# A change to a kernel

A Trainium2 kernel in raw Bass. Each change is traced through the code before it is run; then its result is given, and at the end why.

## The inputs

From the reference program:

~~~python
kernel_name = 'mk_audio_tower_d2_tok_audfeat512_r4_b373bf'
~~~

The reference program's inputs, by name, type and shape:

~~~text
x: float32 [64, 256, 80]
L0_tok_W: float32 [128, 400]
L0_tok_b: float32 [128]
L0_tok_gamma: float32 [128]
L0_tok_beta: float32 [128]
L0_attn_ocr_context: int32 [4, 512]
L0_attn_Wq: float32 [128, 128]
L0_attn_bq: float32 [128]
L0_attn_Wk: float32 [128, 128]
L0_attn_bk: float32 [128]
L0_attn_Wv: float32 [128, 128]
L0_attn_bv: float32 [128]
L0_attn_Wo: float32 [128, 128]
L0_attn_bo: float32 [128]
L0_attn_ocr_bias: float32 [128]
L0_ffn_Wr: float32 [8, 128]
L0_ffn_br: float32 [8]
L0_ffn_W1: float32 [8, 128, 256]
L0_ffn_b1: float32 [8, 256]
L0_ffn_W2: float32 [8, 256, 128]
L0_ffn_b2: float32 [8, 128]
L1_attn_W_q: float32 [128, 128]
L1_attn_W_k: float32 [128, 128]
L1_attn_W_v: float32 [512, 128]
L1_attn_W_out: float32 [128, 512]
L1_ffn_ln_g: float32 [128]
L1_ffn_ln_b: float32 [128]
L1_ffn_Wq: float32 [128, 128]
L1_ffn_Wk: float32 [128, 128]
L1_ffn_Wv: float32 [128, 128]
L1_ffn_Wo: float32 [128, 128]
L1_ffn_qn_g: float32 [64]
L1_ffn_kn_g: float32 [64]
L1_ffn_gate_W: float32 [128, 8]
L1_ffn_gate_b: float32 [8]
L1_ffn_W1: float32 [8, 128, 512]
L1_ffn_b1: float32 [8, 512]
L1_ffn_W2: float32 [8, 512, 128]
L1_ffn_b2: float32 [8, 128]
~~~

## The kernel

This version passes the check below. Parts that the changes do not touch are left out, as marked.

~~~python
from contextlib import ExitStack, contextmanager
import numpy as np
import concourse.bass as bass
from concourse import mybir
ALU = mybir.AluOpType
ACT = mybir.ActivationFunctionType
AX = mybir.AxisListType
F32 = mybir.dt.float32
F16 = mybir.dt.float16
BATCH, LENGTH, CHANNELS = 64, 256, 80
TAPS = 5
SEQ = LENGTH - TAPS + 1
D = 128
TILE = SEQ // 2
TILES = 4
TOK = TILES * TILE
PAIRS = BATCH // 2
HEADS, HEAD = 8, 16
GROUPS = HEADS // 2
LIN_VALUE = 64
HEADS2, HEAD2 = 2, 64
EXPERTS = 8
# ... lines 23 to 29 stand in the diff
          ("wq1", D), ("wk1", D), ("wv1", HEADS * LIN_VALUE), ("wo1", HEADS * LIN_VALUE),
          ("wqkv2", 3 * D), ("wo2", D), ("gate0", EXPERTS), ("gate1", EXPERTS),
          ("up0", EXPERTS * CHUNKS0 * 128), ("down0", EXPERTS * CHUNKS0 * D),
          ("up1", EXPERTS * CHUNKS1 * 128), ("down1", EXPERTS * CHUNKS1 * D)]
# ... lines 34 to 60 left out
class Counter:
    def __init__(self, engine, name):
        self.engine, self.round, self.multiples = engine, None, {}
        self.value = engine.alloc_register(name)
    @contextmanager
    def loop(self, rounds):
        with self.engine.Fori(0, rounds) as k:
            self.round, self.multiples = k, {}
            yield Count(1, 0)
            self.round = None
# ... lines 71 to 93 left out
def chunks_before(kind, p):
    first, second = (before_first, before_second)[kind](p)
    return (first + second) * EXPERTS, first * (EXPERTS * CHUNKS0) + second * (EXPERTS * CHUNKS1)
def halves_before(kind, p):
# ... lines 98 to 110 stand in the diff
    return [(kind, p, c) for c in range(EXPERTS * (CHUNKS0, CHUNKS1)[kind])]
def mixture(hidden, output, first, second):
    for a, b in zip(first, second, strict=True):
        if a:
            hidden(*a)
        yield
# ... lines 117 to 154 stand in the diff
    with ExitStack() as ctx:
        def sb(name, shape, dt=F32):
            return ctx.enter_context(nc.sbuf_tensor(name, shape, dt))
        def sem(name):
            return ctx.enter_context(nc.semaphore(name))
# ... lines 160 to 172 left out
        causal = sb("causal", [128, 3, TILE])
        causal_add = sb("causal_add", [128, 3, TILE])
        earlier = sb("earlier", [128, EXPERTS, EXPERTS])
# ... lines 176 to 178 left out
        bn_part = sb("bn_part", [128, PAIRS * 6])
        bn = sb("bn", [128, 2])
        bn_var = sb("bn_var", [128, 1])
# ... lines 182 to 187 stand in the diff
        h_of = (h0, h2)
        xf_hi = sb("xf_hi", [128, 2, 512], F16)
        xf_lo = sb("xf_lo", [128, 2, 512], F16)
        gates = sb("gates", [128, 2, TILES, EXPERTS])
# ... lines 192 to 203 left out
        q16 = [sb(f"q_spread{i}", [128, GROUPS, TOK], F16) for i in range(2)]
        k16 = [sb(f"k_spread{i}", [128, GROUPS, TOK], F16) for i in range(2)]
        pt = [sb("pt0", [128, 8, TOK]), sb("pt1", [128, 4, TOK])]
# ... lines 207 to 219 left out
        v1 = sb("v1", [128, TILES, HEADS, LIN_VALUE + 1])
        o1 = sb("o1", [128, TILES, HEADS, LIN_VALUE])
# ... lines 222 to 229 left out
        pa0 = ctx.enter_context(nc.psum_tensor("pa0", [128, 3, 512], F32))
        pa1 = ctx.enter_context(nc.psum_tensor("pa1", [128, 2, 512], F32))
# ... lines 232 to 237 left out
        over = ts[0][:, 0:256].rearrange("p (t a b) -> p t a b", t=TILES, a=EXPERTS)
        same = ts[0][:, 256:512].rearrange("p (t a b) -> p t a b", t=TILES, a=EXPERTS)
# ... lines 240 to 247 left out
        def W(name, first, width, rows_=128):
            c = COL[name] + first
            return w_hi[0:rows_, c:c + width], w_lo[0:rows_, c:c + width]
        def cols(t):
            return slice(t * TILE, (t + 1) * TILE)
        def by_tile(bank):
            return bank[0:TILE].rearrange("p (t d) -> p t d", t=TILES)
        def head_rows(hd):
            return slice(64 * (hd % 2), 64 * (hd % 2) + 64)
# ... lines 257 to 266 left out
        both = ("ln_stats ln_aggr var_ready rstd_ready xn_ready turned hi_ready lo_ready q_proj k_proj spread "
                "q_spread k_spread logit_ready l_biased l_max l_shifted l_exp l_sum l_rec gate_ready "
                "gate_turned gate_t_ready bias2_ready h_biased")
        S0 = {name: sem(name + "_0") for name in both.split()}
        S1 = {name: sem(name + "_1") for name in both.split()}
        SS = (S0, S1)
        for name in ("z_ready z_turned h_ready v_proj qk_hi_ready qk_lo_ready v_ready s_raw s_max max_turned "
# ... lines 274 to 280 stand in the diff
            S1[name] = sem(name)
        F = {name: sem(name) for name in "pre_ready hid_ready hid_hi_done hid_used gated".split()}
# ... lines 283 to 286 left out
        def _(sp):
# ... lines 288 to 297 left out
            def load_x(k, u):
                sp.wait_ge(T["x_turned"], n(k * 2 + u - 1))
                src = x_dram[bass.ds(n.index(k * 4 + 2 * u), 2)].rearrange("b (w l) c -> l b w c", w=2)
                dst = x_in[u][:, 0:TILES * CHANNELS].rearrange("p (b w c) -> p b w c", b=2, w=2)
# ... lines 302 to 317 left out
            def load_y(p):
                sp.wait_ge(S0["z_ready"], n(p))
                sp.dma_start(y_in[:], y_dram[n.index(p)]).then_inc(y_loaded, 16)
            def store_out(p):
                experts_before, _ = chunks_before(1, p)
                sp.wait_ge(F["gated"], n(experts_before + EXPERTS))
                dst = out_dram[bass.ds(n.index(p * 2), 2)].rearrange("b (t q) d -> q b t d", t=2)
                src = h2[0:TILE].rearrange("p (b t) d -> p b t d", b=2)
                for b in range(2):
                    sp.dma_start(dst[:, b], src[:, b]).then_inc(out_sent, 16)
# ... lines 328 to 337 stand in the diff
        def _(pool):
# ... lines 339 to 342 left out
            steps = [0]
# ... lines 344 to 374 left out
            def norm(a, count):
# ... lines 376 to 391 stand in the diff
                    for i in (2 * g, 2 * g + 1):
                        pool.wait_ge(S0["p_exp"], n(p * 16 + i + 1))
                        strip = pt[0][0:TILE, i % 8, :]
                        strip = bass.AP(strip.tensor, strip.offset, [list(strip.ap[0]), [SEQ + TILE - BAND, 2],
                                                                     [1, BAND_WIDTH]])
                        nc.gpsimd.tensor_tensor(strip, strip, band[0:TILE], ALU.mult).then_inc(S0["p_band"], 1)
                    yield
                for _ in range(5):
                    yield
                norm(0, p * 2 + 1)
                for _ in range(10):
                    yield
            def linear_and_causal_attention(p):
                pool.wait_ge(S1["h_biased"], n(p))
                first, _ = chunks_before(0, p)
# ... lines 407 to 409 left out
                nc.gpsimd.tensor_copy(h1[0:TILE], h0[0:TILE]).then_inc(S1["carried"], 1)
# ... lines 411 to 413 left out
                counted = n(p)
# ... lines 415 to 421 stand in the diff
                    yield
# ... lines 423 to 431 left out
            def hidden(kind, p, c):
                _, before = chunks_before(kind, p)
                if c % 2 == 1 or POOL_EVEN:
                    pool.wait_ge(F["hid_hi_done"], n(before + c + 1))
                    nc.gpsimd.tensor_tensor(hid_lo[:, c % 8], hid[:, c % HIDS], hid_hi[:, c % 8],
# ... lines 437 to 443 stand in the diff
            act.wait_ge(started, 1)
            for i in range(PIECES):
                act.wait_ge(w_loaded[i], 16)
                nc.scalar.copy(w_hi[:, i * PIECE:(i + 1) * PIECE], staging[i % 2]).then_inc(w_hi_done, 1)
# ... lines 448 to 473 left out
            def spread_keys(a, p):
                for g in range(GROUPS):
                    bank = (GROUPS + g) % (3, 2)[a]
                    act.wait_ge(SS[a]["spread"], n(p * 8 + GROUPS + g + 1))
# ... lines 478 to 481 left out
                nc.scalar.activation(lge[a][0:TILE], lg[a][0:TILE], ACT.Exp).then_inc(SS[a]["l_exp"], 1)
# ... lines 483 to 496 stand in the diff
                yield
                act.wait_ge(S0["q_proj"], n(p + 1))
                nc.scalar.activation(qk_hi[0][:, 0], pa0[:, 0, 0:TOK], ACT.Identity,
                                     bias=q_bias[:, 0:1]).then_inc(S0["qk_hi_ready"], 1)
                act.wait_ge(S0["k_proj"], n(p + 1))
                nc.scalar.activation(qk_hi[0][:, 1], pa0[:, 2, 0:TOK], ACT.Identity,
                                     bias=vec[:, V_BK:V_BK + 1]).then_inc(S0["qk_hi_ready"], 1)
                yield
# ... lines 505 to 519 stand in the diff
                yield
                for _ in range(3):
# ... lines 522 to 532 left out
            def linear_and_causal_attention(p):
# ... lines 534 to 539 left out
                nc.scalar.activation(fs1[:, 0, 0:TOK], pa1[:, 0, 0:TOK], ACT.Exp).then_inc(S1["el_exp"], 1)
# ... lines 541 to 550 stand in the diff
                                       ).then_inc(S1["v1_ready"], 1)
# ... lines 552 to 558 stand in the diff
                    yield
                for _ in range(3):
# ... lines 561 to 563 left out
                for i in range(TILES):
                    act.wait_ge(S1["qkv_proj"], n(p * 4 + i + 1))
                    nc.scalar.copy(qkv[0:TILE, i], pa1[0:TILE, i % 2, 0:3 * D]).then_inc(S1["qkv_ready"], 1)
# ... lines 567 to 574 left out
                for i in range(4):
                    b, hd = i // 2, i % 2
# ... lines 577 to 602 left out
            def hidden(kind, p, c):
                _, before = chunks_before(kind, p)
                half = halves_before(kind, p)
                bias = (V_B0, V_B1)[kind] + c
                func = (ACT.Gelu, ACT.Gelu_apprx_tanh)[kind]
                act.wait_ge(F["pre_ready"], n(before + c + 1))
                act.wait_ge(hid_lo_done[c % 2], n(half + (c - HIDS) // 2 + 1))
                nc.scalar.activation(hid[:, c % HIDS], pf[:, c % 2, 0:TOK], func,
# ... lines 611 to 617 stand in the diff
            dve.wait_ge(started, 1)
# ... lines 619 to 657 left out
            def norm_stats(a, count, h, twice=False):
                S = SS[a]
                for i in range(TILES):
                    last = nc.vector.bn_stats(st[a][0:TILE, i], h[0:TILE, i])
                last.then_inc(S["ln_stats"], 1)
                counted = n(count + 1)
                dve.wait_ge(started, 1)
                dve.wait_ge(S["ln_stats"], counted)
                for i in range(TILES):
                    last = nc.vector.bn_aggr(mv[a][0:TILE, i], st[a][0:TILE, i])
                last.then_inc(S["ln_aggr"], 1)
                dve.wait_ge(S["ln_aggr"], n(count + 1))
                scale, shift = (1.0 + EPS, EPS * EPS) if twice else (1.0, EPS)
                nc.vector.tensor_scalar(ve[a][0:TILE], mv[a][0:TILE, :, 1], scale, shift, ALU.mult,
                                        ALU.add).then_inc(S["var_ready"], 1)
            def norm_apply(a, count, h, t):
                S = SS[a]
                dve.wait_ge(S["rstd_ready"], n(count + 1))
                dve.wait_ge(S["turned"], n(t))
                for i in range(TILES):
                    last = nc.vector.tensor_scalar(xn[a][0:TILE, i], h[0:TILE, i], mv[a][0:TILE, i, 0:1],
                                                   rstd[a][0:TILE, i:i + 1], ALU.subtract, ALU.mult)
                last.then_inc(S["xn_ready"], 1)
# ... lines 681 to 687 left out
            def wide(ap):
                return ap.unsqueeze(2).to_broadcast([TILE, TILES, EXPERTS])
            def gate_logits(a, p):
                S = SS[a]
                dve.wait_ge(S["logit_ready"], n(p + 1))
                first = (R_G0, R_G1)[a]
# ... lines 694 to 701 left out
            def gate_softmax(a, p):
                S = SS[a]
# ... lines 704 to 708 left out
                done = S["gate_ready"] if a else S["probs"]
                nc.vector.tensor_tensor(gates[0:TILE, 1] if a else lg[0][0:TILE], lge[a][0:TILE],
                                        wide(lmax[a][0:TILE]), ALU.mult).then_inc(done, 1)
            def gate_top2(p):
# ... lines 713 to 723 left out
                nc.vector.tensor_tensor(over[0:TILE], over[0:TILE], same[0:TILE], ALU.add).then_inc(S0["ranks4"], 1)
                dve.wait_ge(S0["ranks4"], n(p + 1))
                nc.vector.tensor_reduce(lge[0][0:TILE], over[0:TILE], AX.X, ALU.add).then_inc(S0["ranks5"], 1)
# ... lines 727 to 729 left out
            def add_bias2(a, p, h_in, h_out):
# ... lines 731 to 737 stand in the diff
                                        bn_shift[:, 0:1], ALU.mult, ALU.subtract).then_inc(S0["z_ready"], 1)
                yield
# ... lines 740 to 748 stand in the diff
                dve.wait_ge(S0["qk_hi_ready"], n(p * 2 + 1))
                nc.vector.scalar_tensor_tensor(qk_lo[0][:, 0], pa0[:, 0, 0:TOK], q_bias[:, 0:1], qk_hi[0][:, 0],
                                               ALU.add, ALU.subtract).then_inc(S0["qk_lo_ready"], 1)
                dve.wait_ge(S0["qk_hi_ready"], n(p * 2 + 2))
                nc.vector.scalar_tensor_tensor(qk_lo[0][:, 1], pa0[:, 2, 0:TOK], vec[:, V_BK:V_BK + 1],
                                               qk_hi[0][:, 1], ALU.add, ALU.subtract).then_inc(S0["qk_lo_ready"], 1)
                dve.wait_ge(S0["v_proj"], n(p + 1))
                bv = rows[0:TILE, R_BV:R_BV + D].rearrange("p (h d) -> p h d", h=HEADS)
                for i in range(TILES):
                    last = nc.vector.tensor_tensor(v0[0:TILE, i, :, 0:HEAD],
                                                   pa0[0:TILE, 1, i * D:(i + 1) * D].rearrange(
                                                       "p (h d) -> p h d", h=HEADS), bv, ALU.add)
                last.then_inc(S0["v_ready"], 1)
                yield
# ... lines 763 to 768 stand in the diff
                    b, hd = i // HEADS, i % HEADS
                    dve.wait_ge(S0["s_raw"], n(p * 16 + i + 1))
                    nc.vector.tensor_reduce(minus_max[0:TILE, 2 * b:2 * b + 2, hd // 2, 64 * (hd % 2) + 48],
                                            pa0[0:TILE, i % 3, 0:TOK].rearrange("p (t k) -> p t k", t=2),
# ... lines 773 to 780 left out
                def divide(b):
                    dve.wait_ge(S0["pv_done"], n(p * 16 + 8 * b + 8))
                    o = pa0[0:TILE, 2, 0:2 * HEADS * (HEAD + 1)].rearrange("p (t d) -> p t d", d=HEAD + 1)
                    nc.vector.reciprocal(rec[0:TILE, b], o[:, :, HEAD]).then_inc(S0["o_rec"], 1)
                    dve.wait_ge(S0["o_rec"], n(p * 2 + b + 1))
                    nc.vector.tensor_tensor(
                        xn[0][0:TILE, 2 * b:2 * b + 2].rearrange("p t (h d) -> p (t h) d", d=HEAD), o[:, :, 0:HEAD],
                        rec[0:TILE, b].unsqueeze(2).to_broadcast([TILE, 16, HEAD]), ALU.mult
                    ).then_inc(S0["o_ready"], 1)
# ... lines 790 to 798 left out
                yield
# ... lines 800 to 810 stand in the diff
                gate_logits(0, p)
# ... lines 812 to 814 left out
                yield
# ... lines 816 to 822 stand in the diff
                first, _ = chunks_before(0, p)
                dve.wait_ge(F["gated"], n(first + EXPERTS))
                norm_stats(1, p * 2, h0)
                yield
# ... lines 827 to 833 stand in the diff
                    c = p * 2 + j + 1
                    dve.wait_ge(S1["el_exp"], n(c))
                    nc.vector.tensor_scalar(ts[1][:, 0:TOK], fs1[:, j, 0:TOK], 1.0, None, ALU.min
                                            ).then_inc(S1["el_min"], 1)
                    dve.wait_ge(S1["el_min"], n(c))
                    nc.vector.scalar_tensor_tensor(fs1[:, j, 0:TOK], pa1[:, j, 0:TOK], 0.0, ts[1][:, 0:TOK],
                                                   ALU.max, ALU.add).then_inc(S1["el_map"], 1)
                    dve.wait_ge(S1["el_map"], n(c))
                    nc.vector.tensor_copy(qk_hi[1][:, j], fs1[:, j, 0:TOK]).then_inc(S1["el_hi"], 1)
# ... lines 843 to 857 stand in the diff
                                            bank[:, :, :, LIN_VALUE], 1e-6, None, ALU.max).then_inc(S1["den_done"], 1)
                    dve.wait_ge(S1["den_done"], n(p * 8 + g8 + 1))
                    nc.vector.reciprocal(inv_den[0:TILE, g8 % 2], den[0:TILE, g8 % 2]).then_inc(S1["den_rec"], 1)
# ... lines 861 to 878 stand in the diff
                    yield
                yield
                dve.wait_ge(S1["wo1_ready"], n(p + 1))
                dve.wait_ge(S1["carried"], n(p + 1))
                nc.vector.tensor_tensor(h1[0:TILE], by_tile(pa1[:, 0]), h1[0:TILE], ALU.add).then_inc(S1["h_lin"], 1)
# ... lines 884 to 952 left out
            def hidden(kind, p, c):
                _, before = chunks_before(kind, p)
# ... lines 955 to 961 left out
            def output(kind, p, j):
                experts_before, before = chunks_before(kind, p)
# ... lines 964 to 966 left out
                if m == per - 1:
                    dve.wait_ge(F["hid_used"], n(before + (e + 1) * per))
                    if e == 0:
                        dve.wait_ge(SS[kind]["h_biased"], n(p + 1))
                    dve.wait_ge(F["gated"], n(experts_before + e))
                    for i in range(TILES):
                        last = nc.vector.scalar_tensor_tensor(
# ... lines 974 to 980 stand in the diff
            def mm3(out, a, b, start=True, stop=True, skip=False):
# ... lines 982 to 1055 left out
            def gate_bias2(a, p):
                pe.wait_ge(SS[a]["gate_t_ready"], n(p + 1))
                for i in range(TILES):
# ... lines 1059 to 1065 stand in the diff
                pe.wait_ge(S0["z_ready"], n(p + 1))
                pe.wait_ge(S0["h_biased"], n(p))
                for i in range(TILES):
                    last = nc.tensor.transpose(pa0[0:TILE, 0, i * D:(i + 1) * D], z[:, cols(i)], ident[:])
# ... lines 1070 to 1086 left out
                pe.wait_ge(S0["v_ready"], n(p + 1))
                spread_queries(0, p)
# ... lines 1089 to 1094 stand in the diff
                        yield
                    b, hd = i // HEADS, i % HEADS
# ... lines 1097 to 1114 left out
                def scores(i):
                    b, hd = i // HEADS, i % HEADS
# ... lines 1117 to 1124 left out
                def values(i):
                    b, hd = i // HEADS, i % HEADS
# ... lines 1127 to 1129 left out
                    for j in range(2):
                        first = (j * HEADS + hd) * (HEAD + 1)
# ... lines 1132 to 1172 left out
            def linear_and_causal_attention(p):
                yield
                yield
                pe.wait_ge(S1["xn_ready"], n(p * 2 + 1))
                pe.wait_ge(S1["h_biased"], n(p))
# ... lines 1178 to 1180 left out
                xt = (xt_hi[1][:], xt_lo[1][:])
                mm3(pa1[:, 0, 0:TOK], W("wq1", 0, D), xt).then_inc(S1["q_proj"], 1)
# ... lines 1183 to 1191 stand in the diff
                            pe.wait_ge(S1["v1_ready"], n(p * 4 + i - 1))
# ... lines 1193 to 1199 stand in the diff
                spread_queries(1, p)
                yield
# ... lines 1202 to 1232 stand in the diff
                    if c < 4:
                        if c == 0:
                            pe.wait_ge(S1["o1_norm"], n(p * 8 + 8))
# ... lines 1236 to 1268 left out
                for i in range(4):
                    b, hd = i // 2, i % 2
# ... lines 1271 to 1281 left out
                for i in range(5):
# ... lines 1283 to 1290 left out
                    if i >= 1:
                        j = i - 1
                        b, hd = j // 2, j % 2
                        pe.wait_ge(S1["p2t_ready"], n(p * 4 + j + 1))
                        for qt, blocks in ((0, ((0, 0),)), (1, ((0, 1), (1, 2)))):
                            first = ((2 * b + qt) * HEADS2 + hd) * HEAD2
# ... lines 1297 to 1320 left out
            def hidden(kind, p, c):
                _, before = chunks_before(kind, p)
# ... lines 1323 to 1325 left out
            def output(kind, p, j):
                experts_before, before = chunks_before(kind, p)
                half = halves_before(kind, p)
                per = (CHUNKS0, CHUNKS1)[kind]
                e, m = j // per, j % per
                pe.wait_ge(F["hid_hi_done"], n(before + j + 1))
                pe.wait_ge(hid_lo_done[j % 2], n(half + j // 2 + 1))
                if m == 0:
                    pe.wait_ge(F["gated"], n(experts_before + e))
                for i in range(TILES):
                    last = mm3(pf[0:TILE, 2, i * D:(i + 1) * D],
                               (hid_hi[:, j % 8, cols(i)], hid_lo[:, j % 8, cols(i)]),
# ... lines 1338 to 1344 stand in the diff
    from concourse import mybir as _mybir
# ... lines 1346 to 1355 left out
    weights = {
# ... lines 1357 to 1365 left out
    columns = [a["L0_tok_b"], a["L0_tok_gamma"], a["L0_tok_beta"], a["L0_attn_bq"], a["L0_attn_ocr_bias"],
               a["L0_attn_bk"], a["L1_ffn_ln_g"], a["L1_ffn_ln_b"], _np.tile(a["L1_ffn_qn_g"], HEADS2),
               _np.tile(a["L1_ffn_kn_g"], HEADS2), *a["L0_ffn_b1"].reshape(-1, 128), *a["L1_ffn_b1"].reshape(-1, 128)]
# ... lines 1369 to 1377 left out
    args = [nc.dram_tensor(name, v.shape, _mybir.dt.from_np(v.dtype), kind="ExternalInput").ap()
            for name, v in arrays.items()]
    args.append(nc.dram_tensor("out", (BATCH, SEQ, D), F32, kind="ExternalOutput").ap())
    program(nc, *args)
    return _run(nc, [arrays], core_ids=[0]).results[0]["out"]
~~~

## The check

Each version is built for the chip and then run in the instruction-level simulator with its race detector on. The run must end, and the outputs must be finite and agree with the reference within bounds. A version can fail by a data race, a semaphore race, a deadlock, NaN or inf, wrong values, a read of memory that it has not written, or a refusal by the build. The simulator fills memory that was never written with NaN and refuses most reads of bytes that still belong to an earlier tile. The race detector takes semaphore waits and drains, with what follows from them, as order. Queue order serves between TensorE's matmuls and transposes, except in the row-tile case below; on another engine it does not order a compute instruction's write after an earlier compute instruction's read, whatever the distance. It also counts as data races, when nothing orders them, two engines on one PSUM bank and 32-partition quadrant, reads included; two matmuls from different row tiles of one tiling mode into one bank and quadrant; and two Pool instructions in which different Q7 cores both read or both write the same 16 partitions, the cores being counted from each operand's start partition. A wait on an engine's compute instruction covers its earlier compute instructions. Most reads of SBUF or PSUM bytes last written under another tensor's name are refused, padding included.

## Change 1, to the kernel above

~~~diff
--- before.py
+++ after.py
@@ -23,7 +23,7 @@
 CHUNKS0, CHUNKS1 = 2, 4
 EPS = 1e-5
 BAND, BAND_WIDTH = 5, 131
-POOL_EVEN = False
+POOL_EVEN = True
 HIDS = 2
 LAG = 4
 WIDTHS = [("tok", TAPS * D), ("wq0", D), ("wk0", D), ("wv0", D), ("wo0", D),
@@ -98,13 +98,19 @@
     first, second = (before_first, before_second)[kind](p)
     return first * (EXPERTS * CHUNKS0 // 2) + second * (EXPERTS * CHUNKS1 // 2)
 SLOTS = 2 * EXPERTS * (CHUNKS0 + CHUNKS1)
-A0_STEPS, A1_STEPS = 41, 53
-A0_OVER, A1_OVER = 66, 93
+QK_STEPS, A0_STEPS, A1_STEPS = 9, 32, 49
+def spread(begin, over, *paces):
+    weights = [weight for steps, weight in paces for _ in range(steps)]
+    return [begin + sum(weights[:i]) * over // sum(weights) for i in range(len(weights))]
+QK_AT = spread(66, 30, (9, 4))
+A0_AT = spread(0, 66, (9, 4), (11, 4), (12, 4))
+A1_AT = spread(0, 94, (9, 4), (13, 4), (7, 4), (7, 4), (6, 4), (7, 4))
+assert (len(QK_AT), len(A0_AT), len(A1_AT)) == (QK_STEPS, A0_STEPS, A1_STEPS)
 def weave(slots, *parts):
     done = [0] * len(parts)
     for i in range(slots):
-        for j, (steps, over, part) in enumerate(parts):
-            while done[j] < steps and done[j] * over < (i + 1) * steps:
+        for j, (at, part) in enumerate(parts):
+            while done[j] < len(at) and at[done[j]] <= i:
                 next(part)
                 done[j] += 1
 def chunks_of(kind, p):
@@ -117,38 +123,47 @@
         if b:
             output(*b)
         yield
-def run_rounds(first_attention, second_attention, hidden, output, n):
-    def body(r, second_mixture, following):
-        linear, later = second_attention(r), [None] * LAG
-        if second_mixture and following:
-            mixtures = mixture(hidden, output, chunks_of(1, r - 1)[LAG:] + chunks_of(0, r + 1) + chunks_of(1, r)[:LAG],
-                               chunks_of(1, r - 1) + chunks_of(0, r + 1))
-            weave(SLOTS, (SLOTS, SLOTS, mixtures), (A1_STEPS, A1_OVER, linear),
-                  (A0_STEPS, A0_OVER, first_attention(r + 1)))
-        elif following:
-            share = A1_STEPS // 2
-            weave(A0_STEPS, (share, A0_STEPS, linear), (A0_STEPS, A0_STEPS, first_attention(r + 1)))
-            slots = 2 * (EXPERTS * CHUNKS0 + LAG)
-            mixtures = mixture(hidden, output, chunks_of(0, r + 1) + chunks_of(1, r)[:LAG],
-                               later + chunks_of(0, r + 1))
-            weave(slots, (slots, slots, mixtures), (A1_STEPS - share, slots - 6, linear))
-        else:
-            slots = 2 * EXPERTS * CHUNKS1
-            mixtures = mixture(hidden, output, chunks_of(1, r - 1)[LAG:] + later, chunks_of(1, r - 1))
-            weave(slots, (slots, slots, mixtures), (A1_STEPS - 3, slots, linear))
-            for _ in linear:
-                pass
+def run_rounds(queries_and_keys, first_attention, second_attention, hidden, output, n):
+    later = [None] * LAG
+    def body(r, start_next):
+        mixtures = mixture(hidden, output, chunks_of(1, r - 1)[LAG:] + chunks_of(0, r + 1) + chunks_of(1, r)[:LAG],
+                           chunks_of(1, r - 1) + chunks_of(0, r + 1))
+        parts = [(range(SLOTS), mixtures), (A0_AT, first_attention(r + 1)), (A1_AT, second_attention(r))]
+        if start_next:
+            parts.append((QK_AT, queries_and_keys(r + 2)))
+        weave(SLOTS, *parts)
+    def first_body():
+        linear = second_attention(0)
+        share = A0_STEPS // 2
+        weave(A0_STEPS, (range(share, A0_STEPS), linear), (range(A0_STEPS), first_attention(1)))
+        slots = 2 * (EXPERTS * CHUNKS0 + LAG)
+        mixtures = mixture(hidden, output, chunks_of(0, 1) + chunks_of(1, 0)[:LAG], later + chunks_of(0, 1))
+        weave(slots, (range(slots), mixtures), (spread(0, slots - 6, (A1_STEPS - share, 1)), linear),
+              (spread(0, slots, (QK_STEPS, 1)), queries_and_keys(2)))
+    def last_body():
+        r = PAIRS - 1
+        linear = second_attention(r)
+        slots = 2 * EXPERTS * CHUNKS1
+        mixtures = mixture(hidden, output, chunks_of(1, r - 1)[LAG:] + later, chunks_of(1, r - 1))
+        weave(slots, (range(slots), mixtures), (spread(0, slots, (A1_STEPS - 3, 1)), linear))
+        for _ in linear:
+            pass
     def alone(kind, p):
-        chunks, later = chunks_of(kind, p), [None] * LAG
-        for _ in mixture(hidden, output, chunks + later, later + chunks):
+        chunks = chunks_of(kind, p)
+        slots = 2 * (len(chunks) + LAG)
+        parts = [(range(slots), mixture(hidden, output, chunks + later, later + chunks))]
+        if kind == 0:
+            parts.append((spread(0, slots, (QK_STEPS, 1)), queries_and_keys(p + 1)))
+        weave(slots, *parts)
+    for part in (queries_and_keys(0), first_attention(0)):
+        for _ in part:
             pass
-    for _ in first_attention(0):
-        pass
     alone(0, 0)
-    body(0, False, True)
-    with n.loop(PAIRS - 2) as k:
-        body(k + 1, True, True)
-    body(PAIRS - 1, True, False)
+    first_body()
+    with n.loop(PAIRS - 3) as k:
+        body(k + 1, True)
+    body(PAIRS - 2, False)
+    last_body()
     alone(1, PAIRS - 1)
 def program(nc, x_dram, w_dram, vec_dram, row_dram, b2_dram, out_dram):
     y_dram = nc.dram_tensor("y_scratch", (PAIRS, 128, TOK), F32, kind="Internal").ap()
@@ -182,6 +197,7 @@
         bn_rstd = sb("bn_rstd", [128, 1])
         bn_scale = sb("bn_scale", [128, 1])
         bn_shift = sb("bn_shift", [128, 1])
+        ha = sb("ha", [128, TILES, D])
         h0 = sb("h0", [128, TILES, D])
         h1 = sb("h1", [128, TILES, D])
         h2 = sb("h2", [128, TILES, D])
@@ -274,7 +290,7 @@
                      "q_shifted st_ready p_exp p_band pv_done o_rec o_ready wo_ready h_bo h_attn probs "
                      "ranks1 ranks2 ranks3 ranks4 ranks5").split():
             S0[name] = sem(name)
-        for name in ("carried el_exp el_min el_map el_hi el_lo v1_ones v1_proj v1_ready at_raw at_ready av_done "
+        for name in ("carried el_exp el_min el_map el_hi el_lo v1_ones v1_proj v1_ready at_raw at_ready off_ready av_done "
                      "den_done den_rec o1_norm wo1_ready h_lin aff_ready qkv_proj qkv_ready sq_ready ss_sum "
                      "ss_ready rn_ready qkn_ready qk2_turned q2_ready k2_ready s2_raw s2_masked s2_max p2_ready "
                      "p2_turned p2t_ready pv2_done rs_rec o2_ready y_proj y_hi y_lo").split():
@@ -328,10 +344,11 @@
             load_y(0)
             load_y(1)
             load_y(2)
-            with n.loop(PAIRS - 3) as k:
+            load_y(3)
+            with n.loop(PAIRS - 4) as k:
                 store_out(k)
-                load_y(k + 3)
-            for p in range(PAIRS - 3, PAIRS):
+                load_y(k + 4)
+            for p in range(PAIRS - 4, PAIRS):
                 store_out(p)
             sp.wait_ge(out_sent, 32 * PAIRS)
         @block.gpsimd
@@ -376,16 +393,17 @@
                 pool.wait_ge(SS[a]["var_ready"], n(count + 1))
                 nc.gpsimd.tensor_tensor(rstd[a][0:TILE], ve[a][0:TILE], minus_half[0:TILE, 0:TILES],
                                         ALU.pow).then_inc(SS[a]["rstd_ready"], 1)
-            def softmax_attention(p):
+            def softmax_queries_and_keys(p):
                 yield
                 yield
                 yield
                 norm(0, p * 2)
                 for _ in range(6):
                     yield
+            def softmax_attention(p):
                 pool.wait_ge(S0["xn_ready"], n(p * 2 + 1))
                 bo = rows[0:TILE, R_BO:R_BO + D].unsqueeze(1).to_broadcast([TILE, TILES, D])
-                nc.gpsimd.tensor_tensor(h0[0:TILE], h0[0:TILE], bo, ALU.add).then_inc(S0["h_bo"], 1)
+                nc.gpsimd.tensor_tensor(ha[0:TILE], ha[0:TILE], bo, ALU.add).then_inc(S0["h_bo"], 1)
                 for _ in range(9):
                     yield
                 for g in range(8):
@@ -415,7 +433,7 @@
                 pool.wait_ge(started, 1)
                 pool.wait_ge(S1["h_biased"], counted)
                 nc.gpsimd.memset(v1[0:TILE, :, :, LIN_VALUE:LIN_VALUE + 1], 1.0).then_inc(S1["v1_ones"], 1)
-                for _ in range(29):
+                for _ in range(25):
                     yield
                 norm(1, p * 2 + 1)
                 for _ in range(4):
@@ -437,7 +455,7 @@
                                             ALU.subtract).then_inc(hid_lo_done[c % 2], 1)
             def output(kind, p, j):
                 pass
-            run_rounds(softmax_attention, linear_and_causal_attention, hidden, output, n)
+            run_rounds(softmax_queries_and_keys, softmax_attention, linear_and_causal_attention, hidden, output, n)
         @block.scalar
         def _(act):
             n = Counter(act, "wait_act")
@@ -483,14 +501,13 @@
             def gate(a, p):
                 act.wait_ge(SS[a]["gate_turned"], n(p + 1))
                 nc.scalar.copy(gate_t[a][:], pa[a][0:EXPERTS, GATES_T[a], 0:TOK]).then_inc(SS[a]["gate_t_ready"], 1)
-            def softmax_attention(p):
+            def softmax_queries_and_keys(p):
                 yield
                 yield
                 yield
                 act.wait_ge(S0["z_turned"], n(p + 1))
-                act.wait_ge(S1["carried"], n(p))
-                act.wait_ge(S1["xn_ready"], n(p * 2 - 1))
-                nc.scalar.copy(h0[0:TILE], by_tile(pa0[:, 0])).then_inc(S0["h_ready"], 1)
+                act.wait_ge(S0["h_biased"], n(p))
+                nc.scalar.copy(ha[0:TILE], by_tile(pa0[:, 0])).then_inc(S0["h_ready"], 1)
                 yield
                 yield
                 high(0, p * 3, xt_hi[0][:])
@@ -505,15 +522,17 @@
                 yield
                 spread_keys(0, p)
                 yield
+            def softmax_attention(p):
                 for _ in range(9):
                     yield
-                for g in range(8):
-                    for i in (2 * g, 2 * g + 1):
+                for g in range(4):
+                    for i in range(4 * g, 4 * g + 4):
                         act.wait_ge(S0["st_ready"], n(p * 16 + i + 1))
                         act.wait_ge(S0["pv_done"], n(p * 16 + i - 7))
                         nc.scalar.activation(pt[0][0:TILE, i % 8], pa0[0:TILE, i % 2, 0:TOK], ACT.Exp,
                                              scale=HEAD ** -0.5).then_inc(S0["p_exp"], 1)
                     yield
+                    yield
                 for _ in range(3):
                     yield
                 high(0, p * 3 + 1, ot_hi[0][:, 0])
@@ -541,10 +560,9 @@
                 act.wait_ge(S1["k_proj"], n(p + 1))
                 nc.scalar.activation(fs1[:, 1, 0:TOK], pa1[:, 1, 0:TOK], ACT.Exp).then_inc(S1["el_exp"], 1)
                 yield
-                yield
-                for half in range(2):
+                for tiles in ((0,), (1, 2), (3,)):
                     act.wait_ge(S1["v1_ones"], n(p + 1))
-                    for i in (2 * half, 2 * half + 1):
+                    for i in tiles:
                         act.wait_ge(S1["v1_proj"], n(p * 4 + i + 1))
                         nc.scalar.copy(v1[0:TILE, i, :, 0:LIN_VALUE],
                                        pa1[0:TILE, i % 2].rearrange("p (h d) -> p h d", h=HEADS)
@@ -552,7 +570,11 @@
                     yield
                 spread_keys(1, p)
                 yield
-                for _ in range(17):
+                for i in range(13):
+                    if i < 12 and i % 3 == 0:
+                        act.wait_ge(S1["at_raw"], n(p * 12 + i + 1))
+                        act.wait_ge(S1["av_done"], n(p * 8 + 2 * (i // 3) - 2))
+                        nc.scalar.copy(pt[1][0:TILE, i % 4], pa1[0:TILE, 0, 0:TOK]).then_inc(S1["off_ready"], 1)
                     yield
                 for c in range(4):
                     high(1, p * 7 + 1 + c, ot_hi[1][:, c % 2])
@@ -611,7 +633,7 @@
                                      bias=vec[:, bias:bias + 1]).then_inc(F["hid_ready"], 1)
             def output(kind, p, j):
                 pass
-            run_rounds(softmax_attention, linear_and_causal_attention, hidden, output, n)
+            run_rounds(softmax_queries_and_keys, softmax_attention, linear_and_causal_attention, hidden, output, n)
         @block.vector
         def _(dve):
             n = Counter(dve, "wait_dve")
@@ -731,7 +753,7 @@
                 dve.wait_ge(SS[a]["bias2_ready"], n(p + 1))
                 nc.vector.tensor_tensor(h_out[0:TILE], by_tile(pa[a][:, BIAS2[a]]), h_in[0:TILE],
                                         ALU.add).then_inc(SS[a]["h_biased"], 1)
-            def softmax_attention(p):
+            def softmax_queries_and_keys(p):
                 dve.wait_ge(y_loaded, n.plain((p + 1) * 16))
                 dve.wait_ge(S0["pv_done"], n(p * 16))
                 nc.vector.tensor_scalar(z, y_in[:], bn_scale[:, 0:1],
@@ -740,9 +762,9 @@
                 yield
                 yield
                 dve.wait_ge(S0["h_ready"], n(p + 1))
-                norm_stats(0, p * 2, h0)
-                yield
-                norm_apply(0, p * 2, h0, p * 3)
+                norm_stats(0, p * 2, ha)
+                yield
+                norm_apply(0, p * 2, ha, p * 3)
                 yield
                 low(0, p * 3, xt_lo[0][:], xt_hi[0][:])
                 yield
@@ -763,6 +785,7 @@
                 spread_queries(0, p)
                 yield
                 yield
+            def softmax_attention(p):
                 for i in range(16):
                     if i and i % 2 == 0:
                         yield
@@ -800,11 +823,11 @@
                 yield
                 dve.wait_ge(S0["wo_ready"], n(p + 1))
                 dve.wait_ge(S0["h_bo"], n(p + 1))
-                nc.vector.tensor_tensor(h0[0:TILE], by_tile(pa0[:, 0]), h0[0:TILE], ALU.add).then_inc(S0["h_attn"], 1)
+                nc.vector.tensor_tensor(ha[0:TILE], by_tile(pa0[:, 0]), ha[0:TILE], ALU.add).then_inc(S0["h_attn"], 1)
                 dve.wait_ge(S0["h_attn"], n(p + 1))
-                norm_stats(0, p * 2 + 1, h0)
-                yield
-                norm_apply(0, p * 2 + 1, h0, p * 3 + 2)
+                norm_stats(0, p * 2 + 1, ha)
+                yield
+                norm_apply(0, p * 2 + 1, ha, p * 3 + 2)
                 yield
                 low(0, p * 3 + 2, xf_lo[:, 0, 0:TOK], xf_hi[:, 0, 0:TOK])
                 yield
@@ -816,7 +839,9 @@
                 gate_top2(p)
                 yield
                 yield
-                add_bias2(0, p, h0, h0)
+                dve.wait_ge(S1["carried"], n(p))
+                dve.wait_ge(S1["xn_ready"], n(p * 2 - 1))
+                add_bias2(0, p, ha, h0)
                 yield
                 yield
             def linear_and_causal_attention(p):
@@ -827,7 +852,6 @@
                 norm_apply(1, p * 2, h0, p * 7)
                 yield
                 low(1, p * 7, xt_lo[1][:], xt_hi[1][:])
-                yield
                 yield
                 yield
                 for j in range(2):
@@ -843,15 +867,14 @@
                     dve.wait_ge(S1["el_hi"], n(c))
                     nc.vector.tensor_tensor(qk_lo[1][:, j], fs1[:, j, 0:TOK], qk_hi[1][:, j],
                                             ALU.subtract).then_inc(S1["el_lo"], 1)
-                    if j == 0:
-                        yield
+                    yield
                 yield
                 spread_queries(1, p)
                 yield
                 yield
                 def divide(g8):
-                    b, g = g8 // 4, g8 % 4
-                    dve.wait_ge(S1["av_done"], n(p * 16 + 2 * g8 + 2))
+                    b, odd, g = g8 // 4, g8 // 2 % 2, g8 % 2
+                    dve.wait_ge(S1["av_done"], n(p * 8 + g8 + 1))
                     bank = pa1[0:TILE, 1, 0:4 * (LIN_VALUE + 1)].rearrange("p (h t d) -> p h t d", h=2, t=2)
                     dve.wait_ge(S1["o1_norm"], n(p * 8 + g8))
                     nc.vector.tensor_scalar(den[0:TILE, g8 % 2].rearrange("p (h t) -> p h t", h=2),
@@ -861,18 +884,21 @@
                     dve.wait_ge(S1["den_rec"], n(p * 8 + g8 + 1))
                     inv = inv_den[0:TILE, g8 % 2].rearrange("p (h t) -> p h t", h=2).unsqueeze(3).to_broadcast(
                         [TILE, 2, 2, LIN_VALUE])
-                    dst = o1[0:TILE, 2 * b:2 * b + 2, 2 * g:2 * g + 2, :].rearrange("p t h d -> p h t d")
+                    dst = o1[0:TILE, 2 * b:2 * b + 2].rearrange("p t (h r) d -> p h t r d", r=2)[
+                        :, 2 * g:2 * g + 2, :, odd]
                     nc.vector.tensor_tensor(dst, bank[:, :, :, 0:LIN_VALUE], inv, ALU.mult
                                             ).then_inc(S1["o1_norm"], 1)
-                for i in range(17):
-                    if i < 16:
-                        dve.wait_ge(S1["at_raw"], n(p * 16 + i + 1))
-                        dve.wait_ge(S1["av_done"], n(p * 16 + i - 3))
-                        nc.vector.tensor_tensor(pt[1][0:TILE, i % 4, 0:3 * TILE], pa1[0:TILE, 0, 0:3 * TILE],
-                                                causal[0:TILE].rearrange("p a b -> p (a b)"),
+                for i in range(13):
+                    if i < 12 and i % 3:
+                        before = 2 * (i // 3) - (i % 3 - 1)
+                        dve.wait_ge(S1["at_raw"], n(p * 12 + i + 1))
+                        dve.wait_ge(S1["av_done"], n(p * 8 + before))
+                        nc.vector.tensor_tensor(pt[1][0:TILE, i % 4].rearrange("p (t q) -> p t q", t=4),
+                                                pa1[0:TILE, 0, 0:TOK].rearrange("p (t q) -> p t q", t=4),
+                                                causal[0:TILE, 0].unsqueeze(1).to_broadcast([TILE, 4, TILE]),
                                                 ALU.mult).then_inc(S1["at_ready"], 1)
-                    if i >= 2 and i % 2 == 0:
-                        divide((i - 2) // 2)
+                    if (i - 1) % 3 and i > 1:
+                        divide(2 * ((i - 1) // 3) + (i - 1) % 3 - 1)
                     yield
                 for c in range(4):
                     low(1, p * 7 + 1 + c, ot_lo[1][:, c % 2], ot_hi[1][:, c % 2])
@@ -974,7 +1000,7 @@
                             h[0:TILE, i], pf[0:TILE, 2, i * D:(i + 1) * D],
                             gates[0:TILE, kind, i, e:e + 1], h[0:TILE, i], ALU.mult, ALU.add)
                     last.then_inc(F["gated"], 1)
-            run_rounds(softmax_attention, linear_and_causal_attention, hidden, output, n)
+            run_rounds(softmax_queries_and_keys, softmax_attention, linear_and_causal_attention, hidden, output, n)
         @block.tensor
         def _(pe):
             n = Counter(pe, "wait_pe")
@@ -1059,7 +1085,7 @@
                     last = nc.tensor.matmul(pa[a][0:TILE, BIAS2[a], i * D:(i + 1) * D], gate_t[a][:, cols(i)],
                                             b2[:, a], start=True, stop=True)
                 last.then_inc(SS[a]["bias2_ready"], 1)
-            def softmax_attention(p):
+            def softmax_queries_and_keys(p):
                 yield
                 yield
                 yield
@@ -1089,6 +1115,7 @@
                 yield
                 spread_keys(0, p)
                 yield
+            def softmax_attention(p):
                 pe.wait_ge(S0["k_spread"], n(p * 4 + 4))
                 for i in range(16):
                     if i and i % 2 == 0:
@@ -1183,9 +1210,8 @@
                 mm3(pa1[:, 1, 0:TOK], W("wk1", 0, D), xt).then_inc(S1["k_proj"], 1)
                 yield
                 yield
-                yield
-                for half in range(2):
-                    for i in (2 * half, 2 * half + 1):
+                for tiles in ((0,), (1, 2), (3,)):
+                    for i in tiles:
                         if i < 2:
                             pe.wait_ge(S1["el_map"], n(p * 2 + i + 1))
                         else:
@@ -1193,7 +1219,7 @@
                         mm3(pa1[0:TILE, i % 2, 0:HEADS * LIN_VALUE],
                             (xt_hi[1][:, cols(i)], xt_lo[1][:, cols(i)]),
                             W("wv1", 0, HEADS * LIN_VALUE)).then_inc(S1["v1_proj"], 1)
-                    if half == 0:
+                    if i < 3:
                         yield
                 pe.wait_ge(S1["el_lo"], n(p * 2 + 2))
                 pe.wait_ge(S1["v1_ready"], n(p * 4 + 4))
@@ -1202,31 +1228,40 @@
                 spread_keys(1, p)
                 yield
                 pe.wait_ge(S1["k_spread"], n(p * 4 + 4))
-                for i in range(17):
-                    if i < 16:
-                        b, hd = i // HEADS, i % HEADS
-                        if i >= 1:
-                            pe.wait_ge(S1["at_ready"], n(p * 16 + i))
-                        nc.tensor.matmul(pa1[0:TILE, 0, 0:SEQ], k16[1][head_rows(hd), hd // 2, cols(2 * b)],
-                                         q16[1][head_rows(hd), hd // 2, b * SEQ:(b + 1) * SEQ], start=True, stop=True)
-                        nc.tensor.matmul(pa1[0:TILE, 0, SEQ:SEQ + TILE],
-                                         k16[1][head_rows(hd), hd // 2, cols(2 * b + 1)],
-                                         q16[1][head_rows(hd), hd // 2, cols(2 * b + 1)],
-                                         start=True, stop=True).then_inc(S1["at_raw"], 1)
-                    if i >= 1:
-                        j = i - 1
-                        b, hd, g8 = j // HEADS, j % HEADS, j // 2
-                        pe.wait_ge(S1["at_ready"], n(p * 16 + j + 1))
-                        if j % 2 == 0 and g8 >= 1:
-                            pe.wait_ge(S1["o1_norm"], n(p * 8 + g8))
-                        wide = LIN_VALUE + 1
-                        for qt, blocks in ((0, ((0, 0),)), (1, ((0, 1), (1, 2)))):
-                            first = (2 * (hd % 2) + qt) * wide
-                            for m, (kt, blk) in enumerate(blocks):
-                                last = nc.tensor.matmul(pa1[0:TILE, 1, first:first + wide],
-                                                        pt[1][0:TILE, j % 4, cols(blk)],
-                                                        v1[0:TILE, 2 * b + kt, hd], start=(m == 0),
-                                                        stop=(m == len(blocks) - 1))
+                for i in range(13):
+                    if i < 12:
+                        quad, part = i // 3, i % 3
+                        b = quad // 2
+                        if part == 1:
+                            pe.wait_ge(S1["off_ready"], n(p * 4 + quad + 1))
+                        elif i:
+                            pe.wait_ge(S1["at_ready"], n(p * 8 + 2 * quad + part // 2))
+                        for blk in range(4):
+                            if part == 0:
+                                hd, kt, qt = 2 * blk + quad % 2, 0, 1
+                            else:
+                                hd, kt, qt = 4 * (part - 1) + 2 * (blk // 2) + quad % 2, blk % 2, blk % 2
+                            last = nc.tensor.matmul(pa1[0:TILE, 0, cols(blk)],
+                                                    k16[1][head_rows(hd), hd // 2, cols(2 * b + kt)],
+                                                    q16[1][head_rows(hd), hd // 2, cols(2 * b + qt)],
+                                                    start=True, stop=True)
+                        last.then_inc(S1["at_raw"], 1)
+                    if (i - 1) % 3 and i > 1:
+                        quad, part = (i - 1) // 3, (i - 1) % 3
+                        g8 = 2 * quad + part - 1
+                        b, wide = quad // 2, LIN_VALUE + 1
+                        pe.wait_ge(S1["at_ready"], n(p * 8 + g8 + 1))
+                        pe.wait_ge(S1["o1_norm"], n(p * 8 + g8))
+                        off, diagonal = pt[1][0:TILE, 3 * quad % 4], pt[1][0:TILE, (i - 1) % 4]
+                        for m in range(2):
+                            hd = 4 * (part - 1) + 2 * m + quad % 2
+                            for qt, terms in ((0, ((0, diagonal, 2 * m),)),
+                                              (1, ((0, off, hd // 2), (1, diagonal, 2 * m + 1)))):
+                                first = (2 * m + qt) * wide
+                                for t, (kt, factors, blk) in enumerate(terms):
+                                    last = nc.tensor.matmul(pa1[0:TILE, 1, first:first + wide], factors[:, cols(blk)],
+                                                            v1[0:TILE, 2 * b + kt, hd], start=(t == 0),
+                                                            stop=(t == len(terms) - 1))
                         last.then_inc(S1["av_done"], 1)
                     yield
                 for c in range(5):
@@ -1338,7 +1373,7 @@
                                W(("down0", "down1")[kind], j * D, D), m == 0 and i == 0,
                                m == per - 1 and i == 3, True)
                 last.then_inc(F["hid_used"], 1)
-            run_rounds(softmax_attention, linear_and_causal_attention, hidden, output, n)
+            run_rounds(softmax_queries_and_keys, softmax_attention, linear_and_causal_attention, hidden, output, n)
 def kernel(**inputs):
     import numpy as _np
     import concourse.bacc as _bacc
~~~

### Trace

1. The diff, in order.
- `POOL_EVEN` becomes True, which moves the even `hid_lo` chunks to Pool.
- Steps become `QK_STEPS, A0_STEPS, A1_STEPS = 9, 32, 49`; `weave` takes slot lists; `run_rounds` issues queries and keys one round earlier.
- A new buffer `ha` [128,4,128] F32 and a new semaphore `off_ready`; `load_y` runs four ahead.
- Pool, Act, DVE and PE split the softmax generator, and `h0` becomes `ha` inside it.
- Act takes exps in fours; v1 tiles go (0),(1,2),(3).
- Linear attention goes from 16 heads × 3 blocks to 12 banks: per quad, one off-diagonal bank copied by Act and two diagonal banks masked by DVE. `at_raw` counts 12 a round, `at_ready` 8, `av_done` 8, `off_ready` 4.

2. Step counts: does any generator lose its tail or stop early?
- Pool queries part: 3+6 = 9. Pool attention: 9+8+5+10 = 32.
- Act queries part: 3, then two, then the yields around the q/k copies and `spread_keys`, 9. Act attention: four groups of two yields replace eight of one.
- A1 must drop by 4. PE: −1 before the tiles, +1 in them, 17→13. DVE: −1, +1, −4. Act: −1, +1, −4. Pool: 29→25. All agree with 53→49.

3. Rounds.
- Prologue: QK(0), A0(0), then `alone(0,0)` with QK(1). `first_body`: A0(1), A1(0), QK(2).
- The loop has r = 1..PAIRS−3, with A0(r+1) and QK(r+2) up to PAIRS−1. Then `body(PAIRS-2, False)` and `last_body`.
- Every pair gets each part once. `A0_AT` ends below 66 and `QK_AT` starts at 66, so QK(r+2) follows A0(r+1) on each queue.

4. `y_in` against `load_y`. In round r, z of r+2 needs load r+2. The queue issues `load_y(k + 4)` after `store_out(k)`, so k = r−2, whose `gated` count is reached in round r−1. `load_y(3)` waits `z_ready` 3, met by QK(2) in `first_body`, ahead of `store_out(0)`. No cycle appears.

5. `ha`: who writes first, and may it be overwritten early?
- Act writes it with `nc.scalar.copy(ha[0:TILE], by_tile(pa0[:, 0]))` after `z_turned` p+1 and `h_biased` n(p). The latter is raised by `add_bias2(0, p-1, ha, h0)`, the last reader, and the wait covers DVE's earlier reads.
- Pool's `h_bo` waits `xn_ready` 2p+1, after `norm_apply` has read `ha`; DVE's add waits `h_bo`.

6. `h0`: its first write of a pair is now `add_bias2(0, p, ha, h0)`. Readers of the old content are Pool's `carried` copy and linear attention's first norm.
- The new lines wait `carried` n(p) and `xn_ready` n(p*2-1). For p = 1 these are 1 and 1, from A1(0). In `first_body` A1 starts at slot 16 and this add comes near slot 29, so both come earlier in DVE's own order.
- Kind-0 outputs of r+1 come at slot 65 or later, against the add near 59, and wait `h_biased`.

7. Linear attention slots in `pt[1]`, `i % 4`. Bank i reuses the slot of i−4.
- i=3q: the old tenant is part 2 of quad q−2, needing `av_done` 2q−2; Act waits `2 * (i // 3) - 2`.
- i=3q+1: the old tenant is the off block of quad q−1, read by both halves, needing 2q; `before` is 2q.
- i=3q+2: the old tenant is g8 = 2(q−1), needing 2q−1; `before` is 2q−1.
- Across rounds, among the banks: i=0 follows i=8 (g8=5) in its slot, needing 8p−2, which is its wait; i=1 follows i=9, needing 8p, likewise.

8. PSUM bank `pa1[...,0]`.
- i=1 waits `off_ready` 4p+1, so Act has read bank i=0. i=2 waits `at_ready` 8p+1. i=3 waits 8p+2. i=11: quad 3, 8p+7. Each read ends before the next write.
- Row tiles: `hd` has parity `quad % 2` in all four matmuls and all three parts, so a quad uses one row tile. A change of quad passes through an `at_ready` wait, which completes the older matmuls.
- Bank 1: the AV step waits `o1_norm` 8p+g8, so the previous divide has read it. The later matmul of each accumulating pair directly follows its start, so no other `start` clears its bits. The Trainium skill's PSUM page states that a first matmul clears a whole bank's bits but not its data, so finished columns stay.

9. Indices. Off: blk is pair `hd // 2`, k tile 0 × q tile 1, formerly the unmasked block. Diagonals: block 2m is tile 0, 2m+1 is tile 1, as the AV reads them. Divide with g8=5: b=1, odd=0, g=1, heads 4 and 6; PE with quad 2, part 2 gives 4+2m = 4, 6. `causal[0:TILE, 0]` is the diagonal mask for both. The operands are four-dimensional at most, on Act and DVE with PSUM read and SBUF written, which is legal.

10. Does this loop lock? PE at step i waits only on step i−1 of Act and DVE. At i=12 it runs g8=7 with `at_ready` 8p+8 and `o1_norm` 8p+7, from DVE's i=11. Divide uses the same step's `av_done`. It advances.

11. Exps in fours: Act at A0 index 9+2g may wait for scores PE issues one index later.
- In the steady round, indices 9, 11, 13, 15 lie at slots 18, 22, 26, 30, and the following ones at 20, 24, 28, 33. PE must cross its A1 steps in between without an Act copy held behind the exps.
- A1 index k is at `k*94//49`: 16→30, 17→32. Only the window 30..32 holds two. If the bank loop starts at index 9, as the 9 and 13 groups of `A1_AT` indicate, these are i=7, 8, and i=8 needs `at_ready`, not `off_ready`. The other windows hold one.
- The exact PE score step is in left-out lines. With two score banks drained in Act order, the printed lines show no cycle.

12. v1: PE tile 3 and then `v1_ready` 4p+4 sit in one step near slot 11, before the exp phase; Act's tile 3 is the same step. Tile 1 waits `el_map` 2, now one DVE step earlier. This closes.

13. Pool for even chunks: `if c % 2 == 1 or POOL_EVEN` waits `hid_hi_done` and raises `hid_lo_done[c % 2]`, and Act's and PE's waits keep their counts. Whether DVE drops its even share stands in left-out lines; the flag existed for that and no printed line contradicts it. Both writing would be a data race.

14. Space: `ha` adds 2 KiB a partition; the total cannot be formed. One semaphore is added; well over a hundred names stand against the 256 on the core, of which some are reserved.

15. Forecast. The riskiest new access is Act's write of the off block into `pt[1]` beside DVE's writes, closed by `av_done` at 8p+2q−2 and 8p+`before`. Residual risk is a lock from the regrouped exps or a guard in left-out lines; no printed line leads to a failure, so a pass is expected.

Verdict before the run: it passes the check (chance of passing: 75 in 100).

### Result

The version passed the check.

## Why change 1 passed

A near version failed with a data race:

~~~text
PsumBankConflict: PSUM bank conflict (core 0): PE WRITE(pa1) and the earlier PE WRITE(pa1) both use PSUM bank 3, partitions 0-31, and nothing orders them: the earlier instruction is PE instruction #1319 and engine PE is only synchronized with PE instructions through #1314. PSUM collision: two Tensor Engine matmuls from different row tiles (stationary operands at SBUF partitions 0 and 64, tiling mode 64x128) write the same PSUM bank quadrant (partitions 0-125 and 0-125) without ordering. The PE array runs different row tiles of one tiling mode concurrently; on trn2 this is NRT error 1004 (PSUM_COLLISION) at 4 or more fp32 columns per matmul and silently wrong sums at 1-2 columns.
[cut]
~~~

From that version to this one (the hunks that bear on the fault; 6 others are left out):

~~~diff
--- before.py
+++ after.py
@@ -877,5 +874,5 @@
                 yield
                 def divide(g8):
-                    b, g = g8 // 4, g8 % 4
+                    b, odd, g = g8 // 4, g8 // 2 % 2, g8 % 2
                     dve.wait_ge(S1["av_done"], n(p * 8 + g8 + 1))
                     bank = pa1[0:TILE, 1, 0:4 * (LIN_VALUE + 1)].rearrange("p (h t d) -> p h t d", h=2, t=2)
@@ -888,5 +885,6 @@
                     inv = inv_den[0:TILE, g8 % 2].rearrange("p (h t) -> p h t", h=2).unsqueeze(3).to_broadcast(
                         [TILE, 2, 2, LIN_VALUE])
-                    dst = o1[0:TILE, 2 * b:2 * b + 2, 2 * g:2 * g + 2, :].rearrange("p t h d -> p h t d")
+                    dst = o1[0:TILE, 2 * b:2 * b + 2].rearrange("p t (h r) d -> p h t r d", r=2)[
+                        :, 2 * g:2 * g + 2, :, odd]
                     nc.vector.tensor_tensor(dst, bank[:, :, :, 0:LIN_VALUE], inv, ALU.mult
                                             ).then_inc(S1["o1_norm"], 1)
@@ -1242,7 +1239,7 @@
                         for blk in range(4):
                             if part == 0:
-                                hd, kt, qt = 4 * (quad % 2) + blk, 0, 1
+                                hd, kt, qt = 2 * blk + quad % 2, 0, 1
                             else:
-                                hd, kt, qt = 4 * (quad % 2) + 2 * (part - 1) + blk // 2, blk % 2, blk % 2
+                                hd, kt, qt = 4 * (part - 1) + 2 * (blk // 2) + quad % 2, blk % 2, blk % 2
                             last = nc.tensor.matmul(pa1[0:TILE, 0, cols(blk)],
                                                     k16[1][head_rows(hd), hd // 2, cols(2 * b + kt)],
@@ -1258,7 +1255,7 @@
                         off, diagonal = pt[1][0:TILE, 3 * quad % 4], pt[1][0:TILE, (i - 1) % 4]
                         for m in range(2):
-                            hd = 2 * (g8 % 4) + m
+                            hd = 4 * (part - 1) + 2 * m + quad % 2
                             for qt, terms in ((0, ((0, diagonal, 2 * m),)),
-                                              (1, ((0, off, hd % 4), (1, diagonal, 2 * m + 1)))):
+                                              (1, ((0, off, hd // 2), (1, diagonal, 2 * m + 1)))):
                                 first = (2 * m + qt) * wide
                                 for t, (kt, factors, blk) in enumerate(terms):
~~~

The place most easily broken is four score matmuls sharing bank `pa1[..., 0]` with no wait between them. `head_rows(hd)` starts the stationary operand at partition 0 for an even head and at 64 for an odd one, so head parity is the row tile. The rule, stated in the message and in the Trainium skill's PSUM page, is that matmuls from different row tiles of one tiling mode may not write one bank and quadrant unordered.

Here `hd, kt, qt = 2 * blk + quad % 2, 0, 1` and `4 * (part - 1) + 2 * (blk // 2) + quad % 2` give every matmul of a quad one parity. Parity changes only at `part == 0` of the next quad, behind the `at_ready` wait, which follows DVE's read of the older matmuls.

The near version had `4 * (quad % 2) + blk`: heads 0, 1, 2, 3, rows 0, 64, 0, 64, back to back. Its diagonal line mixed parities too. The message fits: row tiles 0 and 64, both writes in `pa1`, PE synchronized only through #1314 while #1319 is unordered. The pair is likely two of these four matmuls. `divide` and the AV heads were regrouped to match. The earlier kernel wrote one head per bank turn and waited `at_ready` between heads.

On a chip. No chip run of this version is shown, and a pass in the simulator leaves that open.

The trace in hindsight. The forecast was right. Step 8 decided it, though step 15 ranks the `pt[1]` slots as riskiest.
Step 6, "both come earlier in DVE's own order": `carried` is raised by Pool's `tensor_copy`. "near slot 29" and "near 59": the add is A0 index 30, so slots 30 and 61, still before 65.
Step 10, "waits only on step i−1": at i=5, `o1_norm` 8p+2 comes from `divide(1)` at i=3.
Step 12, "near slot 11": with step 11's loop start at index 9, tile 3 is index 7, slot 13.
Steps 11 and 13 rested on left-out lines; the pass settles both doubts in the simulator, and the unformed space total of step 14.

To carry over. When several per-head matmuls of one tiling mode are packed into one PSUM bank and quadrant without waits or drains between them, list each one's stationary start partition: the heads in a group must share a row tile, and a change of row tile in that bank and quadrant needs a wait that covers the earlier matmuls or an explicit drain.
